# A change to a kernel

A Trainium2 kernel in Tile for eight cores. Each change is traced through the code before it is run; then its result is given, and at the end why.

## The inputs

From the reference program:

~~~python
kernel_name = 'mk_prb_d1_jaxref_r4_14a4fa'
~~~

The reference program's inputs, by name, type and shape, before any split over the cores:

~~~text
L0_attn_x: bfloat16 [1, 4096, 256]
L0_attn_in_proj_w: bfloat16 [1024, 256]
L0_attn_conv_w: bfloat16 [512, 1, 4]
L0_attn_conv_b: bfloat16 [512]
L0_attn_x_proj_w: bfloat16 [544, 512]
L0_attn_dt_proj_w: bfloat16 [512, 512]
L0_attn_dt_proj_b: bfloat16 [512]
L0_attn_A_log: bfloat16 [512, 16]
L0_attn_D: bfloat16 [512]
L0_attn_out_proj_w: bfloat16 [256, 512]
L0_ffn_gate_w: bfloat16 [256, 8]
L0_ffn_w1: bfloat16 [8, 256, 1024]
L0_ffn_w2: bfloat16 [8, 1024, 256]
~~~

## The kernel

This version passes the check below. Lines that stand in the diff are not repeated here, as marked.

~~~python
import concourse.bass as bass
import concourse.tile as tile
from concourse import mybir
from concourse.expressions import smax
BF = mybir.dt.bfloat16
F32 = mybir.dt.float32
ALU = mybir.AluOpType
ACT = mybir.ActivationFunctionType
GROUPS = [list(range(8))]
NCH = 4
# ... lines 11 to 16 stand in the diff
    nc = tc.nc
    x = ins["L0_attn_x"]
    w_in = ins["L0_attn_in_proj_w"]
    w_conv = ins["L0_attn_conv_w"]
    b_conv = ins["L0_attn_conv_b"]
    w_xp = ins["L0_attn_x_proj_w"]
    w_dt = ins["L0_attn_dt_proj_w"]
    b_dt = ins["L0_attn_dt_proj_b"]
    a_log = ins["L0_attn_A_log"]
    d_vec = ins["L0_attn_D"]
    w_out = ins["L0_attn_out_proj_w"]
    w_gate = ins["L0_ffn_gate_w"]
    w1 = ins["L0_ffn_w1"]
    w2 = ins["L0_ffn_w2"]
    out = outs[0]
    pid = nc.partition_id()
    bc_dram = [nc.dram_tensor(f"bc_dram{j}", [32, CT], BF) for j in range(NCH)]
    with (
        tc.sbuf_pool(name="const", bufs=1) as cp,
# ... lines 36 to 168 stand in the diff
        xact = cp.tile([128, 4, NCH, 128], BF, name="xact")
        zs = cp.tile([128, 4, NCH, 128], BF, name="zs")
# ... lines 171 to 205 stand in the diff
            with tc.collective(replica_groups=GROUPS, shared_outs=[rx[:], bc_dram[j][:, :]], sems=2) as cc:
                n = cc.remote_dma_broadcast_einops(bc_dram[j][:, :], bcs[j][:], remote_sem=cc.sems[0],
                                                   repeat="R s t -> S s (R t)")
                cc.wait_inc(cc.sems[0], n, acquire=[bc_dram[j][:, :]])
                n = 0
                for c in range(2):
                    n += cc.remote_dma_broadcast_einops(
# ... lines 213 to 335 stand in the diff
        def stage_c(j):
            gt = wp.tile([128, 4, 128], BF, name="gt", bufs=2)
            nc.vector.tensor_tensor(out=gt[:], in0=y_rx[j][:], in1=zs[:, :, j, :], op=ALU.mult)
            nc.vector.tensor_tensor(out=gt[:], in0=gt[:], in1=dxz[:, :, j, :], op=ALU.add)
# ... lines 340 to 396 stand in the diff
~~~

## The check

Each version is built for the chip and then run in the instruction-level simulator with its race detector on. The run must end, and the outputs must be finite and agree with the reference within bounds. A version can fail by a data race, a semaphore race, a deadlock, NaN or inf, wrong values, a read of memory that it has not written, or a refusal by the build. The simulator fills memory that was never written with NaN and refuses most reads of bytes that still belong to an earlier tile. Tile gives a tile its slot at its first write; tiles of one tag take their slots in the order in which the code first writes them, while other ready work may be reordered; a deadlock over slots is found when the kernel is built.

## Change 1, to the kernel above

~~~diff
--- before.py
+++ after.py
@@ -11,6 +11,7 @@
 CT = 1024
 NPAIR = 8
 NE = 8
+NWARM = 10
 def input_shard_spec():
     return {}
 def kernel(tc, ins, outs):
@@ -36,133 +37,40 @@
         tc.sbuf_pool(name="work", bufs=2) as wp,
         tc.psum_pool(name="psum", bufs=2) as pp,
     ):
-        def pa(shape, dt=F32):
-            return pp.tile(shape, dt, tag="pa", bufs=3, name="pa")
         xt = cp.tile([128, NCH, 256], BF, name="xt")
         xh = cp.tile([12, 256], BF, name="xh")
-        nc.sync.dma_start(out=xt[:, 0, :], in_=x[0, bass.ds(pid * 128, 128), :])
-        nc.sync.dma_start(out=xh[0:3, :], in_=x[0, bass.ds(smax(pid * 128 - 3, 0), 3), :])
-        for j in range(1, NCH):
-            nc.sync.dma_start(out=xh[3 * j:3 * j + 3, :], in_=x[0, bass.ds(pid * 128 + (CT * j - 3), 3), :])
         win_n = wp.tile([128, 8, 256], BF, name="win_n", bufs=1)
-        wiv = w_in[:, :].rearrange("(a p) k -> p a k", p=128)
-        nc.sync.dma_start(out=win_n[:, 0:4, :], in_=wiv[:, 0:4, :])
         cw = cp.tile([128, 4, 4], BF, name="cw")
         cb = cp.tile([128, 4], BF, name="cb")
         dtb = cp.tile([128, 4], BF, name="dtb")
         dv = cp.tile([128, 4], BF, name="dv")
-        nc.sync.dma_start(out=cw[:], in_=w_conv[:, 0, :].rearrange("(a p) k -> p a k", p=128))
         wnat = wp.tile([128, 2, 4, 512], BF, name="wnat", tag="hT", bufs=2)
         wxp_n = wnat[:, 0]
         wdt_n = wnat[:, 1]
         wxb_n = wp.tile([32, 512], BF, name="wxb_n", bufs=1)
-        nc.sync.dma_start(out=wdt_n, in_=w_dt[:, :].rearrange("(a p) k -> p a k", p=128))
-        nc.sync.dma_start(out=wxp_n, in_=w_xp[0:512, :].rearrange("(a p) k -> p a k", p=128))
-        nc.sync.dma_start(out=wxb_n[:], in_=w_xp[512:544, :])
-        nc.sync.dma_start(out=cb[:], in_=b_conv[:].rearrange("(a p) -> p a", p=128))
-        nc.sync.dma_start(out=dtb[:], in_=b_dt[:].rearrange("(a p) -> p a", p=128))
         al = cp.tile([128, 8], BF, name="al")
-        for c in range(2):
-            for a in range(4):
-                nc.sync.dma_start(
-                    out=al[64 * c + 16 * a:64 * c + 16 * a + 16, :],
-                    in_=a_log[bass.ds(pid * 16 + 128 * a, 16), 8 * c:8 * c + 8],
-                )
-        for j in range(1, NCH):
-            nc.sync.dma_start(out=xt[:, j, :], in_=x[0, bass.ds(pid * 128 + CT * j, 128), :])
-        nc.sync.dma_start(out=win_n[:, 4:8, :], in_=wiv[:, 4:8, :])
-        nc.sync.dma_start(out=dv[:], in_=d_vec[:].rearrange("(a p) -> p a", p=128))
         gw = cp.tile([128, 2, NE], BF, name="gw")
-        nc.sync.dma_start(out=gw[:], in_=w_gate[:, :].rearrange("(k p) e -> p k e", p=128))
         wout_n = wp.tile([128, 2, 512], BF, name="wout_n", bufs=1)
-        nc.sync.dma_start(out=wout_n[:], in_=w_out[:, :].rearrange("(a p) k -> p a k", p=128))
         ident = cp.tile([128, 128], BF, name="ident")
-        ones = cp.tile([128, 128], BF, name="ones")
-        nc.vector.memset(ones[:], 1.0)
-        nc.gpsimd.affine_select(out=ident[:], in_=ones[:], pattern=[[-1, 128]], compare_op=ALU.is_equal,
-                                fill=0.0, base=0, channel_multiplier=1)
+        ones = cp.tile([128, 256], BF, name="ones")
         sel = cp.tile([128, 2, 128], BF, name="sel")
-        nc.gpsimd.memset(sel[:], 0.0)
-        for h in range(2):
-            for c in range(2):
-                nc.gpsimd.tensor_copy(sel[64 * c:64 * c + 64, h, 64 * h:64 * h + 64],
-                                      ident[64 * c:64 * c + 64, 64 * c:64 * c + 64])
         hm = cp.tile([12, 8], F32, name="hm")
-        nc.gpsimd.memset(hm[:], 1.0)
-        nc.gpsimd.memset(hm[0:3, 0:1], 0.0)
         mhalf = cp.tile([128, 1], F32, name="mhalf")
-        nc.vector.memset(mhalf[:], -0.5)
         mv = cp.tile([128, NCH, 2], F32, name="mv")
         rstd = cp.tile([128, NCH], F32, name="rstd")
         xn = cp.tile([128, NCH, 256], BF, name="xn")
         xhn = cp.tile([12, 256], BF, name="xhn")
-        def layernorm(src, m_v, r_s, dst, P, mask=None):
-            st = wp.tile([128, 6], F32, name="st", bufs=3)
-            nc.vector.bn_stats(out=st[0:P, :], in_=src)
-            nc.vector.bn_aggr(out=m_v, in_=st[0:P, :])
-            nc.vector.tensor_scalar_add(st[0:P, 0:1], m_v[:, 1:2], 1e-5)
-            nc.gpsimd.tensor_tensor(out=r_s, in0=st[0:P, 0:1], in1=mhalf[0:P, :], op=ALU.pow)
-            if mask is not None:
-                nc.vector.tensor_tensor(out=r_s, in0=r_s, in1=mask, op=ALU.mult)
-            nc.vector.tensor_scalar(out=dst, in0=src, scalar1=m_v[:, 0:1], scalar2=r_s, op0=ALU.subtract, op1=ALU.mult)
         hmv = cp.tile([12, 2], F32, name="hmv")
         hrs = cp.tile([12, 1], F32, name="hrs")
-        layernorm(xt[:, 0, :], mv[:, 0, :], rstd[:, 0:1], xn[:, 0, :], 128)
-        layernorm(xh[:], hmv[:], hrs[:], xhn[:], 12, mask=hm[:, bass.ds(pid, 1)])
         xnT = cp.tile([128, 2, NCH, 131], BF, name="xnT")
-        def transpose_to(dst, src_list, rows=128, eng=None):
-            n = len(src_list)
-            ps = pp.tile([128, n, 128], BF, tag="pa", bufs=3, name="pt")
-            for i, s in enumerate(src_list):
-                nc.tensor.transpose(ps[:, i, 0:rows], s, ident[0:rows, 0:rows])
-            if eng == "act":
-                nc.scalar.copy(out=dst, in_=ps[:, :, 0:rows])
-            else:
-                nc.vector.tensor_copy(dst, ps[:, :, 0:rows])
         winT = cp.tile([128, 2, 1024], BF, name="winT")
-        for k in range(2):
-            transpose_to(winT[:, k, 0:512].rearrange("p (a q) -> p a q", a=4),
-                         [win_n[:, a, 128 * k:128 * k + 128] for a in range(4)], eng="act" if k else None)
-        transpose_to(xnT[:, :, 0, 3:131], [xn[:, 0, 128 * k:128 * k + 128] for k in range(2)])
-        hps = pp.tile([128, 2, 12], BF, tag="pa", bufs=3, name="hps")
-        for k in range(2):
-            nc.tensor.transpose(hps[:, k, :], xhn[:, 128 * k:128 * k + 128], ident[0:12, 0:12])
-        for k in range(2):
-            nc.vector.tensor_copy(xnT[:, k, :, 0:3], hps[:, k, :].rearrange("p (j t) -> p j t", j=NCH))
-        cwf = cp.tile([128, 4, 4], F32, name="cwf")
-        nc.vector.tensor_copy(cwf[:], cw[:])
-        cbf = cp.tile([128, 4], F32, name="cbf")
-        nc.vector.tensor_copy(cbf[:], cb[:])
-        dtbf = cp.tile([128, 4], F32, name="dtbf")
-        nc.vector.tensor_copy(dtbf[:], dtb[:])
-        dvf = cp.tile([128, 4], F32, name="dvf")
-        nc.vector.tensor_copy(dvf[:], dv[:])
         dcw = cp.tile([128, 4, 4, 128], BF, name="dcw")
         dcb = cp.tile([128, 4, 128], BF, name="dcb")
         ddt = cp.tile([128, 4, 128], BF, name="ddt")
-        for a in range(4):
-            for k in range(4):
-                nc.vector.tensor_scalar_mul(dcw[:, a, k, :], ident[:], cwf[:, a, k:k + 1])
-            nc.vector.tensor_scalar_mul(dcb[:, a, :], ident[:], cbf[:, a:a + 1])
-            nc.vector.tensor_scalar_mul(ddt[:, a, :], ident[:], dtbf[:, a:a + 1])
+        dvf = cp.tile([128, 4], F32, name="dvf")
         wdtT = cp.tile([128, 4, 512], BF, name="wdtT")
         wxbT = cp.tile([128, 4, 128], BF, name="wxbT")
         wcT = cp.tile([128, 4, 512], BF, name="wcT")
-        def prep_dt():
-            nc.gpsimd.memset(wxbT[:], 0.0)
-            for k in range(4):
-                transpose_to(wdtT[:, k, :].rearrange("p (a q) -> p a q", a=4),
-                             [wdt_n[:, a, 128 * k:128 * k + 128] for a in range(4)], eng="act" if k % 2 else None)
-            transpose_to(wxbT[:, :, 0:32], [wxb_n[:, 128 * k:128 * k + 128] for k in range(4)], rows=32)
-            for m in range(4):
-                ps = pa([128, 512])
-                for e in range(4):
-                    nc.tensor.matmul(ps[:], lhsT=wxp_n[:, e, 128 * m:128 * m + 128], rhs=wdtT[:, e, :],
-                                     start=(e == 0), stop=(e == 3))
-                if m % 2:
-                    nc.scalar.copy(out=wcT[:, m, :], in_=ps[:])
-                else:
-                    nc.vector.tensor_copy(wcT[:, m, :], ps[:])
         afl = cp.tile([128, 8], F32, name="afl")
         nega = cp.tile([128, 8], F32, name="nega")
         xin = cp.tile([128, 4, NCH, 131], BF, name="xin")
@@ -171,35 +79,160 @@
         tx = [cp.tile([128, 4, 2, 128], BF, name=f"tx{j}") for j in range(NCH)]
         bcs = [cp.tile([32, 128], BF, name=f"bcs{j}") for j in range(NCH)]
         rxs = [None] * NCH
-        def stage_a1(j):
+        xT = cp.tile([128, 2, NCH, 128], BF, name="xT")
+        comb = cp.tile([128, NCH, NE], F32, name="comb")
+        acc = cp.tile([128, NCH, 256], F32, name="acc")
+        woutT = cp.tile([128, 4, 256], BF, name="woutT")
+        dxz = cp.tile([128, 4, NCH, 128], BF, name="dxz")
+        wts = {}
+        hts = {}
+        ats = {}
+        bcb = {}
+        vs = {}
+        gs_ = {}
+        hprev = [None] * NPAIR
+        yps = [None] * NCH
+        y_rx = [None] * NCH
+        def copy(eng, out, in_):
+            if eng == "act":
+                nc.scalar.copy(out=out, in_=in_)
+            else:
+                nc.vector.tensor_copy(out, in_)
+        def h1(shape, dt=F32):
+            return pp.tile(shape, dt, tag="h1", bufs=2, name="h1")
+        def o2(shape, dt=F32):
+            return pp.tile(shape, dt, tag="o2", bufs=2, name="o2")
+        def pa(shape, dt=F32):
+            return pp.tile(shape, dt, tag="pa", bufs=1, name="pa")
+        def loads():
+            wiv = w_in[:, :].rearrange("(a p) k -> p a k", p=128)
+            nc.scalar.dma_start(out=win_n[:, 0:4, :], in_=wiv[:, 0:4, :])
+            nc.sync.dma_start(out=xt[:, 0, :], in_=x[0, bass.ds(pid * 128, 128), :])
+            nc.sync.dma_start(out=xh[0:3, :], in_=x[0, bass.ds(smax(pid * 128 - 3, 0), 3), :])
+            nc.scalar.dma_start(out=wdt_n, in_=w_dt[:, :].rearrange("(a p) k -> p a k", p=128))
+            for j in range(1, NCH):
+                nc.sync.dma_start(out=xh[3 * j:3 * j + 3, :], in_=x[0, bass.ds(pid * 128 + (CT * j - 3), 3), :])
+            nc.scalar.dma_start(out=wxp_n, in_=w_xp[0:512, :].rearrange("(a p) k -> p a k", p=128))
+            nc.sync.dma_start(out=cw[:], in_=w_conv[:, 0, :].rearrange("(a p) k -> p a k", p=128))
+            nc.sync.dma_start(out=cb[:], in_=b_conv[:].rearrange("(a p) -> p a", p=128))
+            nc.sync.dma_start(out=wxb_n[:], in_=w_xp[512:544, :])
+            nc.sync.dma_start(out=dtb[:], in_=b_dt[:].rearrange("(a p) -> p a", p=128))
+            av = a_log[:, :].rearrange("(a t) s -> a t s", a=4)
+            for c in range(2):
+                for a in range(4):
+                    nc.sync.dma_start(out=al[64 * c + 16 * a:64 * c + 16 * a + 16, :],
+                                      in_=a_log[bass.ds(pid * 16 + 128 * a, 16), 8 * c:8 * c + 8])
+            nc.sync.dma_start(out=xt[:, 1:4, :],
+                              in_=x[0, :, :].rearrange("(j t) d -> t j d", j=4)[bass.ds(pid * 128, 128), 1:4, :])
+            nc.sync.dma_start(out=win_n[:, 4:8, :], in_=wiv[:, 4:8, :])
+            nc.sync.dma_start(out=gw[:], in_=w_gate[:, :].rearrange("(k p) e -> p k e", p=128))
+            nc.sync.dma_start(out=dv[:], in_=d_vec[:].rearrange("(a p) -> p a", p=128))
+            nc.sync.dma_start(out=wout_n[:], in_=w_out[:, :].rearrange("(a p) k -> p a k", p=128))
+        def load_w1(e):
+            a1 = wp.tile([128, 2, 1024], BF, name="w1s", bufs=2)
+            nc.sync.dma_start(out=a1[:], in_=w1[e, :, :].rearrange("(k p) f -> p k f", p=128))
+            wts[1, e] = a1
+        def load_w2(e):
+            a2 = wp.tile([128, 8, 256], BF, name="w2s", bufs=2)
+            nc.sync.dma_start(out=a2[:], in_=w2[e, :, :].rearrange("(f p) d -> p f d", p=128))
+            wts[2, e] = a2
+        def constants():
+            nc.vector.memset(ones[:], 1.0)
+            nc.vector.memset(mhalf[:], -0.5)
+            nc.gpsimd.affine_select(out=ident[:], in_=ones[:, 0:128], pattern=[[-1, 128]], compare_op=ALU.is_equal,
+                                    fill=0.0, base=0, channel_multiplier=1)
+            nc.gpsimd.memset(hm[:], 1.0)
+            nc.gpsimd.memset(hm[0:3, 0:1], 0.0)
+            wps = pa([128, 256])
+            for _ in range(NWARM):
+                nc.tensor.matmul(wps[:], lhsT=ones[:, 0:128], rhs=ones[:], start=True, stop=True)
+        def constants2():
+            nc.gpsimd.memset(wxbT[:], 0.0)
+            nc.gpsimd.memset(sel[:], 0.0)
             for h in range(2):
-                ps = pa([128, 2, 131])
+                for c in range(2):
+                    nc.gpsimd.tensor_copy(sel[64 * c:64 * c + 64, h, 64 * h:64 * h + 64],
+                                          ident[64 * c:64 * c + 64, 64 * c:64 * c + 64])
+        def ln_a(src, m_v, r_s, P):
+            st = wp.tile([128, 6], F32, name="st", bufs=5)
+            nc.vector.bn_stats(out=st[0:P, :], in_=src)
+            nc.vector.bn_aggr(out=m_v, in_=st[0:P, :])
+            nc.vector.tensor_scalar_add(st[0:P, 0:1], m_v[:, 1:2], 1e-5)
+            nc.gpsimd.tensor_tensor(out=r_s, in0=st[0:P, 0:1], in1=mhalf[0:P, :], op=ALU.pow)
+        def ln_b(src, m_v, r_s, dst, mask=None):
+            if mask is not None:
+                nc.vector.tensor_tensor(out=r_s, in0=r_s, in1=mask, op=ALU.mult)
+            nc.vector.tensor_scalar(out=dst, in0=src, scalar1=m_v[:, 0:1], scalar2=r_s, op0=ALU.subtract, op1=ALU.mult)
+        def lna(j):
+            ln_a(xt[:, j, :], mv[:, j, :], rstd[:, j:j + 1], 128)
+        def lnb(j):
+            ln_b(xt[:, j, :], mv[:, j, :], rstd[:, j:j + 1], xn[:, j, :])
+        def transpose_to(dst, src_list, pool, rows=128, eng="dve"):
+            n = len(src_list)
+            ps = pool([128, n, 128], BF)
+            for i, s in enumerate(src_list):
+                nc.tensor.transpose(ps[:, i, 0:rows], s, ident[0:rows, 0:rows])
+            copy(eng, dst, ps[:, :, 0:rows])
+        def win_T(k, half, pool, eng):
+            transpose_to(winT[:, k, 512 * half:512 * half + 512].rearrange("p (a q) -> p a q", a=4),
+                         [win_n[:, 4 * half + a, 128 * k:128 * k + 128] for a in range(4)], pool, eng=eng)
+        def xn_T(j, pool, eng):
+            transpose_to(xnT[:, :, j, 3:131], [xn[:, j, 128 * k:128 * k + 128] for k in range(2)], pool, eng=eng)
+        def halo_T(pool):
+            hps = pool([128, 2, 12], BF)
+            for k in range(2):
+                nc.tensor.transpose(hps[:, k, :], xhn[:, 128 * k:128 * k + 128], ident[0:12, 0:12])
+            nc.vector.tensor_copy(xnT[:, :, :, 0:3], hps[:].rearrange("p k (j t) -> p k j t", j=NCH))
+        def diags():
+            idb = ident[:].unsqueeze(1).to_broadcast([128, 16, 128])
+            nc.vector.tensor_tensor(out=dcw[:].rearrange("p a k q -> p (a k) q"), in0=idb,
+                                    in1=cw[:].rearrange("p a k -> p (a k)").unsqueeze(2).to_broadcast([128, 16, 128]),
+                                    op=ALU.mult)
+        def diags2():
+            idb = ident[:].unsqueeze(1).to_broadcast([128, 4, 128])
+            for d, s in ((dcb, cb), (ddt, dtb)):
+                nc.vector.tensor_tensor(out=d[:], in0=idb, in1=s[:].unsqueeze(2).to_broadcast([128, 4, 128]),
+                                        op=ALU.mult)
+        def wdt_T(k, pool, eng):
+            transpose_to(wdtT[:, k, :].rearrange("p (a q) -> p a q", a=4),
+                         [wdt_n[:, a, 128 * k:128 * k + 128] for a in range(4)], pool, eng=eng)
+        def combine(m, pool, eng):
+            ps = pool([128, 512])
+            for e in range(4):
+                nc.tensor.matmul(ps[:], lhsT=wxp_n[:, e, 128 * m:128 * m + 128], rhs=wdtT[:, e, :],
+                                 start=(e == 0), stop=(e == 3))
+            copy(eng, wcT[:, m, :], ps[:])
+        def in_proj(j, pool, engs):
+            for h in range(2):
+                ps = pool([128, 2, 131])
                 for aa in range(2):
                     a = 2 * h + aa
                     for k in range(2):
                         nc.tensor.matmul(ps[:, aa, :], lhsT=winT[:, k, 128 * a:128 * a + 128], rhs=xnT[:, k, j, :],
                                          start=(k == 0), stop=(k == 1))
-                nc.vector.tensor_copy(xin[:, 2 * h:2 * h + 2, j, :], ps[:])
-            ps = pa([128, 4, 128])
+                copy(engs[h], xin[:, 2 * h:2 * h + 2, j, :], ps[:])
+        def conv(j, pool):
+            ps = pool([128, 4, 128])
             for a in range(4):
+                nc.tensor.matmul(ps[:, a, :], lhsT=dcb[:, a, :], rhs=ones[:, 0:128], start=True, stop=False)
                 for k in range(4):
                     nc.tensor.matmul(ps[:, a, :], lhsT=dcw[:, a, k, :], rhs=xin[:, a, j, k:k + 128],
-                                     start=(k == 0), stop=False)
-                nc.tensor.matmul(ps[:, a, :], lhsT=dcb[:, a, :], rhs=ones[:], start=False, stop=True)
+                                     start=False, stop=(k == 3))
             nc.scalar.activation(out=xact[:, :, j, :], in_=ps[:], func=ACT.Silu)
-        def stage_a2(j):
-            ps = pa([128, 4, 128])
+        def bcproj(j, pool, eng):
+            ps2 = pool([128, 128])
+            for m in range(4):
+                nc.tensor.matmul(ps2[:], lhsT=wxbT[:, m, :], rhs=xact[:, m, j, :], start=(m == 0), stop=(m == 3))
+            copy(eng, bcs[j][:], ps2[0:32, :])
+        def delta(j, pool):
+            ps = pool([128, 4, 128])
             for a in range(4):
+                nc.tensor.matmul(ps[:, a, :], lhsT=ddt[:, a, :], rhs=ones[:, 0:128], start=True, stop=False)
                 for m in range(4):
                     nc.tensor.matmul(ps[:, a, :], lhsT=wcT[:, m, 128 * a:128 * a + 128], rhs=xact[:, m, j, :],
-                                     start=(m == 0), stop=False)
-                nc.tensor.matmul(ps[:, a, :], lhsT=ddt[:, a, :], rhs=ones[:], start=False, stop=True)
+                                     start=False, stop=(m == 3))
             nc.scalar.activation(out=tx[j][:, :, 0, :], in_=ps[:], func=ACT.Softplus)
             nc.vector.tensor_tensor(out=tx[j][:, :, 1, :], in0=tx[j][:, :, 0, :], in1=xact[:, :, j, :], op=ALU.mult)
-            ps2 = pa([128, 128])
-            for m in range(4):
-                nc.tensor.matmul(ps2[:], lhsT=wxbT[:, m, :], rhs=xact[:, m, j, :], start=(m == 0), stop=(m == 3))
-            nc.vector.tensor_copy(bcs[j][:], ps2[0:32, :])
         def exchange(j):
             rx = wp.tile([128, 8, 2, 128], BF, name="rx", bufs=2)
             rxs[j] = rx
@@ -213,123 +246,117 @@
                         rx[64 * c:64 * c + 64], tx[j][:], remote_sem=cc.sems[1],
                         rearrange="R (S i) a b t -> S (a i) R b t", sizes=dict(i=16))
                 cc.wait_inc(cc.sems[1], n, acquire=[rx[:]])
-        def stage_z(j):
-            ps = pa([128, 4, 128])
+        def zproj(j, pool):
+            ps = pool([128, 4, 128])
             for a in range(4):
                 for k in range(2):
                     nc.tensor.matmul(ps[:, a, :], lhsT=winT[:, k, 512 + 128 * a:512 + 128 * a + 128],
                                      rhs=xnT[:, k, j, 3:131], start=(k == 0), stop=(k == 1))
             nc.scalar.activation(out=zs[:, :, j, :], in_=ps[:], func=ACT.Silu)
-        hprev = [None] * NPAIR
-        ats = {}
-        def exps(j):
-            for p in range(NPAIR):
-                at = wp.tile([128, CT], F32, name="at", bufs=8)
-                nc.scalar.activation(out=at[:].rearrange("p (r t) -> p r t", r=8), in_=rxs[j][:, :, 0, :],
-                                     func=ACT.Exp, scale=nega[:, p:p + 1])
-                ats[j, p] = at
-        y_rx = [None] * NCH
-        def scan(j):
-            yps = pp.tile([128, 512], F32, tag="y", bufs=1, name="yps")
-            for p in range(NPAIR):
-                bb = wp.tile([128, CT], BF, name="bb", bufs=4)
-                cb_ = wp.tile([128, CT], BF, name="cbt", bufs=4)
-                for c in range(2):
-                    r = 8 * c + p
-                    nc.sync.dma_start(out=bb[64 * c:64 * c + 64, :], in_=bc_dram[j][r, :].partition_broadcast(64))
-                    nc.sync.dma_start(out=cb_[64 * c:64 * c + 64, :],
-                                      in_=bc_dram[j][16 + r, :].partition_broadcast(64))
-                v = wp.tile([128, CT], BF, name="v", bufs=3)
-                ve = nc.gpsimd if p % 8 != 0 else nc.vector
-                ve.tensor_tensor(out=v[:].rearrange("p (r t) -> p r t", r=8), in0=rxs[j][:, :, 1, :],
-                                 in1=bb[:].rearrange("p (r t) -> p r t", r=8), op=ALU.mult)
-                h = wp.tile([128, CT], BF, name="h", bufs=10)
-                init = 0.0 if j == 0 else hprev[p][:, CT - 1:CT]
-                nc.vector.tensor_tensor_scan(out=h[:], data0=ats[j, p][:], data1=v[:], initial=init,
-                                             op0=ALU.mult, op1=ALU.add)
-                hprev[p] = h
-                g = wp.tile([128, CT], BF, name="g", bufs=3)
-                ge = nc.gpsimd if p % 4 == 2 else nc.vector
-                ge.tensor_tensor(out=g[:], in0=h[:], in1=cb_[:], op=ALU.mult)
-                for hh in range(2):
-                    nc.tensor.matmul(yps[:], lhsT=sel[:, hh, :], rhs=g[:, 512 * hh:512 * hh + 512],
-                                     start=(p == 0 and hh == 0), stop=(p == NPAIR - 1 and hh == 1))
+        def exp_(j, p):
+            at = wp.tile([128, CT], F32, name="at", bufs=8)
+            nc.scalar.activation(out=at[:].rearrange("p (r t) -> p r t", r=8), in_=rxs[j][:, :, 0, :],
+                                 func=ACT.Exp, scale=nega[:, p:p + 1])
+            ats[j, p] = at
+        def bcast(i):
+            j, p = divmod(i, NPAIR)
+            t = wp.tile([128, 2, CT], BF, name="bcb", bufs=4)
+            for c in range(2):
+                for m in range(2):
+                    r = 16 * m + 8 * c + p
+                    nc.sync.dma_start(out=t[64 * c:64 * c + 64, m, :], in_=bc_dram[j][r, :].partition_broadcast(64))
+            bcb[i] = t
+        def vmul(i, eng):
+            j, p = divmod(i, NPAIR)
+            v = wp.tile([128, CT], BF, name="v", bufs=3)
+            eng.tensor_tensor(out=v[:].rearrange("p (r t) -> p r t", r=8), in0=rxs[j][:, :, 1, :],
+                              in1=bcb[i][:, 0, :].rearrange("p (r t) -> p r t", r=8), op=ALU.mult)
+            vs[i] = v
+        def scan(i):
+            j, p = divmod(i, NPAIR)
+            h = wp.tile([128, CT], BF, name="h", bufs=10)
+            init = 0.0 if j == 0 else hprev[p][:, CT - 1:CT]
+            nc.vector.tensor_tensor_scan(out=h[:], data0=ats[j, p][:], data1=vs[i][:], initial=init,
+                                         op0=ALU.mult, op1=ALU.add)
+            hprev[p] = h
+        def gmul(i, eng):
+            p = i % NPAIR
+            g = wp.tile([128, CT], BF, name="g", bufs=3)
+            eng.tensor_tensor(out=g[:], in0=hprev[p][:], in1=bcb[i][:, 1, :], op=ALU.mult)
+            gs_[i] = g
+        def ymm(i, first, last):
+            j = i // NPAIR
+            if first:
+                yps[j] = pp.tile([128, 512], F32, tag="y", bufs=1, name="yps")
+            for hh in range(2):
+                nc.tensor.matmul(yps[j][:], lhsT=sel[:, hh, :], rhs=gs_[i][:, 512 * hh:512 * hh + 512],
+                                 start=(first and hh == 0), stop=(last and hh == 1))
+        ytxs = {}
+        def yevac(j, engs):
             ytx = wp.tile([64, CT], BF, name="ytx", bufs=2)
             for hh in range(2):
-                nc.vector.tensor_copy(ytx[:, 512 * hh:512 * hh + 512], yps[64 * hh:64 * hh + 64, :])
+                copy(engs[hh], ytx[:, 512 * hh:512 * hh + 512], yps[j][64 * hh:64 * hh + 64, :])
+            ytxs[j] = ytx
+        def ysend(j):
             yr = cp.tile([128, 4, 128], BF, name=f"yr{j}")
             y_rx[j] = yr
             with tc.collective(replica_groups=GROUPS, shared_outs=[yr[:]], sems=1) as cc:
-                n = cc.remote_dma_broadcast_einops(yr[:], ytx[:], remote_sem=cc.sems[0],
+                n = cc.remote_dma_broadcast_einops(yr[:], ytxs[j][:], remote_sem=cc.sems[0],
                                                    rearrange="R (a i) (S t) -> S (R i) a t", sizes=dict(i=16))
                 cc.wait_inc(cc.sems[0], n, acquire=[yr[:]])
-        xT = cp.tile([128, 2, NCH, 128], BF, name="xT")
-        comb = cp.tile([128, NCH, NE], F32, name="comb")
-        acc = cp.tile([128, NCH, 256], F32, name="acc")
-        def gating():
+        lo = wp.tile([128, NCH, NE], F32, name="lo", bufs=1)
+        mk = wp.tile([128, NCH, NE], F32, name="mk", bufs=1)
+        def gating_a(pool, eng):
             for j in range(NCH):
-                transpose_to(xT[:, :, j, :], [xt[:, j, 128 * k:128 * k + 128] for k in range(2)])
-            gs = pa([128, NE])
+                transpose_to(xT[:, :, j, :], [xt[:, j, 128 * k:128 * k + 128] for k in range(2)], pool, eng=eng)
+        def gating_b(pool):
+            lg = pool([128, NCH + 1, NE])
             for k in range(2):
-                nc.tensor.matmul(gs[:], lhsT=ones[:], rhs=gw[:, k, :], start=(k == 0), stop=(k == 1))
-            gss = wp.tile([128, NE], F32, name="gss", bufs=1)
-            nc.vector.tensor_copy(gss[:], gs[:])
-            lg = pa([128, NCH, NE])
+                nc.tensor.matmul(lg[:, NCH, :], lhsT=ones[:, 0:128], rhs=gw[:, k, :], start=(k == 0), stop=(k == 1))
             for j in range(NCH):
                 for k in range(2):
                     nc.tensor.matmul(lg[:, j, :], lhsT=xT[:, k, j, :], rhs=gw[:, k, :], start=(k == 0), stop=(k == 1))
-            nm = wp.tile([128, NCH], F32, name="nm", bufs=1)
-            nc.vector.tensor_scalar_mul(nm[:], mv[:, :, 0], -1.0)
-            lo = wp.tile([128, NCH, NE], F32, name="lo", bufs=1)
             m8 = wp.tile([128, NCH, 8], F32, name="m8", bufs=1)
-            mk = wp.tile([128, NCH, NE], F32, name="mk", bufs=1)
+            bc = [128, NCH, NE]
+            nc.vector.tensor_tensor(out=lo[:], in0=lg[:, NCH:NCH + 1, :].to_broadcast(bc),
+                                    in1=mv[:, :, 0:1].to_broadcast(bc), op=ALU.mult)
+            nc.vector.tensor_tensor(out=lo[:], in0=lg[:, 0:NCH, :], in1=lo[:], op=ALU.subtract)
+            nc.vector.tensor_tensor(out=lo[:], in0=lo[:], in1=rstd[:].unsqueeze(2).to_broadcast(bc), op=ALU.mult)
+            for j in range(NCH):
+                nc.vector.max(out=m8[:, j, :], in_=lo[:, j, :])
+            nc.vector.tensor_tensor(out=mk[:], in0=lo[:], in1=m8[:, :, 1:2].to_broadcast(bc), op=ALU.is_ge)
+            nc.vector.tensor_tensor(out=lo[:], in0=lo[:], in1=m8[:, :, 0:1].to_broadcast(bc), op=ALU.subtract)
+        def gating_c():
+            bc = [128, NCH, NE]
             sm = wp.tile([128, NCH], F32, name="sm", bufs=1)
-            for j in range(NCH):
-                nc.vector.scalar_tensor_tensor(out=lo[:, j, :], in0=gss[:], scalar=nm[:, j:j + 1], in1=lg[:, j, :],
-                                               op0=ALU.mult, op1=ALU.add)
-                nc.vector.tensor_scalar_mul(lo[:, j, :], lo[:, j, :], rstd[:, j:j + 1])
-                nc.vector.max(out=m8[:, j, :], in_=lo[:, j, :])
-                nc.vector.tensor_scalar(out=mk[:, j, :], in0=lo[:, j, :], scalar1=m8[:, j, 1:2], scalar2=None,
-                                        op0=ALU.is_ge)
-                nc.vector.tensor_scalar(out=lo[:, j, :], in0=lo[:, j, :], scalar1=m8[:, j, 0:1], scalar2=None,
-                                        op0=ALU.subtract)
             nc.scalar.activation(out=lo[:], in_=lo[:], func=ACT.Exp)
             nc.vector.tensor_tensor(out=lo[:], in0=lo[:], in1=mk[:], op=ALU.mult)
             nc.vector.reduce_sum(out=sm[:], in_=lo[:], axis=mybir.AxisListType.X)
             nc.vector.reciprocal(out=sm[:], in_=sm[:])
-            for j in range(NCH):
-                nc.vector.tensor_scalar_mul(comb[:, j, :], lo[:, j, :], sm[:, j:j + 1])
-        wts = {}
-        def load_expert(e):
-            a1 = wp.tile([128, 2, 1024], BF, name="w1s", bufs=2)
-            a2 = wp.tile([128, 8, 256], BF, name="w2s", bufs=2)
-            nc.sync.dma_start(out=a1[:], in_=w1[e, :, :].rearrange("(k p) f -> p k f", p=128))
-            nc.sync.dma_start(out=a2[:], in_=w2[e, :, :].rearrange("(f p) d -> p f d", p=128))
-            wts[e] = (a1, a2)
-        def expert(e):
-            a1, a2 = wts[e]
-            hT = wp.tile([128, 8, 512], BF, name="hT", tag="hT", bufs=2)
+            nc.vector.tensor_tensor(out=comb[:], in0=lo[:], in1=sm[:].unsqueeze(2).to_broadcast(bc), op=ALU.mult)
+        def unit_h(e, q):
+            if q == 0:
+                hts[e] = wp.tile([128, 8, 512], BF, name="hT", tag="hT", bufs=2)
+            ps = h1([128, 2, 512])
+            for f2 in range(2):
+                f = 2 * q + f2
+                for k in range(2):
+                    nc.tensor.matmul(ps[:, f2, :], lhsT=wts[1, e][:, k, 128 * f:128 * f + 128], rhs=xnT[:, k, :, 3:131],
+                                     start=(k == 0), stop=(k == 1))
+            nc.scalar.activation(out=hts[e][:, 2 * q:2 * q + 2, :], in_=ps[:], func=ACT.Gelu_apprx_tanh)
+        def unit_o(e, j):
+            ps = o2([128, 256])
             for f in range(8):
-                ps = pp.tile([128, NCH, 128], F32, tag="h1", bufs=2, name="h1")
-                for k in range(2):
-                    nc.tensor.matmul(ps[:], lhsT=a1[:, k, 128 * f:128 * f + 128], rhs=xnT[:, k, :, 3:131],
-                                     start=(k == 0), stop=(k == 1))
-                nc.scalar.activation(out=hT[:, f, :].rearrange("p (j t) -> p j t", j=NCH), in_=ps[:],
-                                     func=ACT.Gelu_apprx_tanh)
-            for j in range(NCH):
-                ps = pp.tile([128, 256], F32, tag="o2", bufs=2, name="o2")
-                for f in range(8):
-                    nc.tensor.matmul(ps[:], lhsT=hT[:, f, 128 * j:128 * j + 128], rhs=a2[:, f, :],
-                                     start=(f == 0), stop=(f == 7))
-                prev = xt[:, j, :] if e == 0 else acc[:, j, :]
-                nc.vector.scalar_tensor_tensor(out=acc[:, j, :], in0=ps[:], scalar=comb[:, j, e:e + 1], in1=prev,
-                                               op0=ALU.mult, op1=ALU.add)
-        woutT = cp.tile([128, 4, 256], BF, name="woutT")
-        dxz = cp.tile([128, 4, NCH, 128], BF, name="dxz")
-        def prep_out():
+                nc.tensor.matmul(ps[:], lhsT=hts[e][:, f, 128 * j:128 * j + 128], rhs=wts[2, e][:, f, :],
+                                 start=(f == 0), stop=(f == 7))
+            prev = xt[:, j, :] if e == 0 else acc[:, j, :]
+            nc.vector.scalar_tensor_tensor(out=acc[:, j, :], in0=ps[:], scalar=comb[:, j, e:e + 1], in1=prev,
+                                           op0=ALU.mult, op1=ALU.add)
+        def prep_out(pool, eng):
             for k in range(4):
                 transpose_to(woutT[:, k, :].rearrange("p (a q) -> p a q", a=2),
-                             [wout_n[:, a, 128 * k:128 * k + 128] for a in range(2)])
+                             [wout_n[:, a, 128 * k:128 * k + 128] for a in range(2)], pool, eng=eng)
+        def prep_dxz():
             for a in range(4):
                 nc.vector.scalar_tensor_tensor(out=dxz[:, a, :, :], in0=xact[:, a, :, :], scalar=dvf[:, a:a + 1],
                                                in1=zs[:, a, :, :], op0=ALU.mult, op1=ALU.mult)
@@ -340,57 +367,129 @@
             ps = pa([128, 256])
             for a in range(4):
                 nc.tensor.matmul(ps[:], lhsT=gt[:, a, :], rhs=woutT[:, a, :], start=(a == 0), stop=(a == 3))
+            nc.vector.tensor_tensor(out=acc[:, j, :], in0=ps[:], in1=acc[:, j, :], op=ALU.add)
+        def final(j):
             otx = wp.tile([128, 256], BF, name="otx", bufs=2)
-            nc.vector.tensor_tensor(out=otx[:], in0=ps[:], in1=acc[:, j, :], op=ALU.add)
+            nc.scalar.copy(out=otx[:], in_=acc[:, j, :])
             orx = wp.tile([128, 8, 256], BF, name="orx", bufs=2)
             with tc.collective(replica_groups=GROUPS, shared_outs=[orx[:]], sems=1) as cc:
                 n = cc.remote_dma_broadcast_einops(orx[:], otx[:], remote_sem=cc.sems[0], repeat="R p d -> S p R d")
                 cc.wait_inc(cc.sems[0], n, acquire=[orx[:]])
             nc.sync.dma_start(out=out[0, CT * j:CT * j + CT, :].rearrange("(r p) d -> p r d", p=128), in_=orx[:])
-        with tc.manual_schedule(engines={mybir.EngineType.Activation}):
+        V, P_ = nc.vector, nc.gpsimd
+        with tc.manual_schedule():
+            loads()
+            constants()
+            lna(0)
+            ln_a(xh[:], hmv[:], hrs[:], 12)
+            lnb(0)
+            ln_b(xh[:], hmv[:], hrs[:], xhn[:], mask=hm[:, bass.ds(pid, 1)])
+            constants2()
+            win_T(0, 0, o2, "act")
+            win_T(1, 0, o2, "act")
+            xn_T(0, h1, "dve")
+            halo_T(h1)
+            for k in range(4):
+                wdt_T(k, o2, "act")
+            diags()
+            in_proj(0, h1, ("dve", "dve"))
+            diags2()
+            combine(0, o2, "act")
+            combine(1, o2, "dve")
+            conv(0, h1)
+            transpose_to(wxbT[:, :, 0:32], [wxb_n[:, 128 * k:128 * k + 128] for k in range(4)], pa, rows=32)
+            combine(2, o2, "dve")
+            combine(3, o2, "dve")
+            bcproj(0, pa, "dve")
+            delta(0, h1)
+            exchange(0)
             nc.scalar.activation(out=afl[:], in_=al[:], func=ACT.Exp)
             nc.vector.tensor_scalar_mul(nega[:], afl[:], -1.0)
-            prep_dt()
-            stage_a1(0)
-            stage_a2(0)
-            exchange(0)
-            exps(0)
+            load_w1(0)
+            load_w2(0)
+            nc.vector.tensor_copy(dvf[:], dv[:])
             for j in range(1, NCH):
-                layernorm(xt[:, j, :], mv[:, j, :], rstd[:, j:j + 1], xn[:, j, :], 128)
-                transpose_to(xnT[:, :, j, 3:131], [xn[:, j, 128 * k:128 * k + 128] for k in range(2)])
-            for k in range(2):
-                transpose_to(winT[:, k, 512:1024].rearrange("p (a q) -> p a q", a=4),
-                             [win_n[:, 4 + a, 128 * k:128 * k + 128] for a in range(4)])
-            gating()
+                lna(j)
             for j in range(1, NCH):
-                stage_a1(j)
+                lnb(j)
+                xn_T(j, o2, "dve")
+            for j in (1, 2):
+                in_proj(j, h1, ("dve", "dve"))
+                conv(j, h1)
+            gating_a(o2, "dve")
+            for i in range(3):
+                bcast(i)
+            for p in range(NPAIR):
+                exp_(0, p)
+            gating_b(pa)
+            vmul(0, V)
+            vmul(1, V)
+            F = {}
+            def at(i, *fs):
+                F.setdefault(i, []).extend(fs)
+            L = lambda f, *a: (lambda: f(*a))
+            at(0, L(gating_c), L(in_proj, 3, h1, ("dve", "dve")), L(conv, 3, h1))
+            at(1, L(win_T, 0, 1, o2, "dve"), L(win_T, 1, 1, o2, "dve"))
+            at(2, L(zproj, 0, h1), L(zproj, 1, h1))
+            at(3, L(zproj, 2, h1), L(zproj, 3, h1))
+            at(3, L(bcproj, 1, pa, "dve"), L(delta, 1, h1))
+            at(4, L(bcproj, 2, pa, "dve"), L(delta, 2, h1), L(bcproj, 3, pa, "dve"), L(delta, 3, h1))
+            at(5, L(exchange, 1), L(load_w1, 1), L(load_w2, 1))
+            at(5, L(unit_h, 0, 0), L(unit_h, 0, 1))
+            at(6, L(unit_h, 0, 2), L(unit_h, 0, 3), L(prep_out, o2, "dve"))
+            at(7, *[L(exp_, 1, p) for p in range(6)])
+            at(7, L(unit_o, 0, 0), L(unit_o, 0, 1))
+            at(8, L(unit_o, 0, 2), L(unit_o, 0, 3), L(load_w1, 2), L(load_w2, 2), L(prep_dxz))
+            sched = [(8, (1, 2)), (16, (3, 4)), (24, (5, 6, 7))]
+            for b, es in sched:
+                j = b // 8
+                at(b, L(exp_, j, 6), L(exp_, j, 7))
+                at(b + 1, L(yevac, j - 1, ("act", "act")), L(ysend, j - 1))
+                if j < 3:
+                    at(b + 2, L(exchange, j + 1))
+                hu = [(e, q) for e in es for q in range(4)]
+                e0, e1 = es[0], es[1]
+                for k in range(4):
+                    at(b + 1 + k, L(unit_h, *hu[2 * k]), L(unit_h, *hu[2 * k + 1]))
+                ou = [(e, q) for e in es[:2] for q in range(4)]
+                for k in range(4):
+                    at(b + 5 + k, L(unit_o, *ou[2 * k]), L(unit_o, *ou[2 * k + 1]))
+                for n, e in enumerate((es[1] + 1, es[1] + 2)):
+                    if e < NE:
+                        at(b + 5 + n, L(load_w1, e))
+                        at(b + 7 + 2 * n, L(load_w2, e))
+                if j < 3:
+                    at(b + 6, *[L(exp_, j + 1, p) for p in range(3)])
+                    at(b + 7, *[L(exp_, j + 1, p) for p in range(3, 6)])
+            pend = []
+            gpool = (2, 5)
+            for i in range(32):
+                j, p = divmod(i, NPAIR)
+                if i + 3 < 32:
+                    bcast(i + 3)
+                if i + 2 < 32:
+                    vmul(i + 2, P_)
+                scan(i)
+                gp = p in gpool
+                gmul(i, P_ if gp else V)
+                pend.append((i + (2 if gp else 1), i))
+                rdy = sorted(t for t in pend if t[0] <= i)
+                if rdy:
+                    pend = [t for t in pend if t[0] > i]
+                    for _, q in rdy:
+                        ymm(q, q % 8 == 0, q % 8 == 7)
+                for f in F.get(i, []):
+                    f()
+            ymm(31, False, True)
+            yevac(3, ("act", "dve"))
+            ysend(3)
+            for i in sorted(k for k in F if k >= 32):
+                for f in F[i]:
+                    f()
+            for q in range(4):
+                unit_h(7, q)
+            for q in range(4):
+                unit_o(7, q)
             for j in range(NCH):
-                stage_z(j)
-            for j in range(1, NCH):
-                stage_a2(j)
-            load_expert(0)
-            scan(0)
-            exchange(1)
-            load_expert(1)
-            expert(0)
-            exps(1)
-            prep_out()
-            scan(1)
-            exchange(2)
-            for e in (1, 2):
-                load_expert(e + 1)
-                expert(e)
-            exps(2)
-            scan(2)
-            exchange(3)
-            for e in (3, 4, 5):
-                load_expert(e + 1)
-                expert(e)
-            exps(3)
-            load_expert(7)
-            for e in (6, 7):
-                expert(e)
-            for j in range(NCH - 1):
                 stage_c(j)
-            scan(3)
-            stage_c(3)
+                final(j)
~~~

### Trace

1. Hunks in order.
 - Constants: `NWARM = 10` is added.
 - Setup: loads, LayerNorm, transposes and weight preparation become functions. `ones` grows to [128,256]; `pa` goes to bufs=1; `h1` and `o2` become general PSUM pools.
 - Stages: `stage_a1/a2` split into `in_proj`, `conv`, `bcproj` and `delta`. The fp32 copies `cwf`, `cbf` and `dtbf` go.
 - Scan: `exps` becomes `exp_`, and `scan` splits into `bcast`, `vmul`, `scan`, `gmul`, `ymm`, `yevac` and `ysend`. `bb` and `cbt` merge into `bcb` [128,2,CT], bufs=4.
 - Experts: `unit_h` uses two-bank PSUM tiles; `unit_o` and the gating are vectorised.
 - Output: `stage_c` adds into `acc`, and `final` casts and sends.
 - Driver: `tc.manual_schedule()` for every engine, with a table `F` of work run at the end of each of 32 trips.

2. PSUM space. `h1` is at most [128,2,512] fp32 = 4096 bytes = 2 banks, times 2 = 4. `o2` takes 2, `pa` 1, `y` 1. The total is 8 of 8 banks. Each matmul output, for example `ps[:, f2, :]`, is at most 512 fp32 and stays in one bank. Space closes exactly.

3. Accumulation bits in `conv`. For each `a`, the group opens with the `dcb` matmul (`start=True`) and closes at `k == 3` before the next `a` begins. The Trainium skill's PSUM page says that a first matmul clears the bits of the whole bank but not the data. The finished columns of an earlier `a` receive no later addition, so they stay. `delta`, `in_proj` and the `lg` groups of `gating_b` also run one after another. Nothing is lost here.

4. New operands. `diags` multiplies `ident` by `cw`, both broadcast SBUF views, into `dcw` on the vector engine. `gating_b` has one PSUM input (`lg`) and one SBUF input in each instruction. `vmul` and `gmul` on gpsimd touch SBUF only. `ones` is memset before the warm matmuls, and `ident` is made before any transpose. `wxbT` is zeroed in `constants2` before its transpose fills columns 0:32. `dvf` is copied from the loaded `dv` before `prep_dxz` at trip 8. No illegal operand appears.

5. Could tag `hT` (2 slots) lock up? `wnat` takes the first and `hts[0]` the second at trip 5. `hts[1]` at trip 9 takes the slot of `wnat`, last read by `combine(3)` before the loop. `hts[2]` at trip 11 needs `unit_o(0,3)`, at trip 8. `hts[3]` at 17 needs `unit_o(1,3)` at 14; `hts[4]` at 19 needs 16; `hts[5]` at 25 needs 22; `hts[6]` at 27 needs 24; `hts[7]` after the loop needs 30. Every release is earlier in program order.

6. Weights, 2 slots per tag. `load_w1(2)` and `load_w2(2)` stand at trip 8 after `unit_o(0,2)` and `unit_o(0,3)` in the same list. `load_w2(3)` at 15 follows `unit_o(1,3)` at 14. `load_w2(4)` at 17 follows 16; `load_w2(6)` at 25 follows 24; `load_w2(7)` at 31 follows 30. Each load also precedes its use, for example `load_w1(3)` at 13 and `unit_h(3,0)` at 17. This closes.

7. Tag `at`, 8 slots: `exp_(1,0..5)` at the end of trip 7 needs scans 0..5, all done. `exp_(2,0..2)` at 14 needs scans 8..10, and `exp_(2,6)` at 16 needs scan 14. `rx`, 2 slots: `exchange(2)` at trip 10 needs the readers of `rxs[0]`, the last being `vmul(7)` at trip 5. `exchange(3)` at 18 needs `vmul(15)` at 13. All earlier.

8. Tag `y`, one slot: `gmul(8)` puts (9, 8) into `pend`, so `ymm(8, True, ...)` runs in trip 9 before `yevac(0)`, which stands in `F[9]`. Is that a cycle? `ymm(8)` on the tensor queue waits for the two ACT copies of `yevac(0)`. Those copies need `ymm(7)`, issued at trip 8, and earlier ACT work such as `exp_(1,7)`, which does not need `ymm(8)`. `yevac(0)` is also first in `F[9]`, before the Gelu work of `unit_h(1,0)`. The queues differ, so the wait can be met if the manual order is kept per engine.

9. Tag `g`, 3 slots: `gmul(5)` needs `ymm(2)`; (4, 2) is drained at trip 4. `bcb`, 4 slots: `bcast(8)` in trip 5 reuses the slot of `bcb[4]`, last read by `gmul(4)` in trip 4. No lock there.

10. Who writes the bytes that `bcast` reads? It reads `bc_dram[j][r, :]`, and only `exchange(j)` writes `bc_dram[j]`. First trips: `bcast(0..2)` and trips 0..4 (`bcast(3..7)`) have j=0, and `exchange(0)` precedes the loop. Later chunks: `bcast(16)` falls in trip 13, after `exchange(2)` at 10; `bcast(24)` falls in trip 21, after `exchange(3)` at 18.

11. Chunk 1: in trip 5, `if i + 3 < 32: bcast(i + 3)` calls `bcast(8)`, and `divmod(8, 8)` gives j=1, p=0. It reads rows 0, 8, 16 and 24 of `bc_dram[1]`. The table has `at(5, L(exchange, 1), L(load_w1, 1), L(load_w2, 1))`, and `for f in F.get(i, [])` is the last statement of the trip. So the four DMAs are coded before `exchange(1)`. Dependencies follow program order: the read finds no earlier writer, and the later exchange becomes a write after the read. No other line fills `bc_dram[1]`.

12. Does anything delay that read past the exchange? Its waits are the `bcb[4]` slot, its place on the sync queue and the previous DMA on its completion semaphore. `exchange(1)` also lists `bc_dram[j][:, :]` in `shared_outs`, so it orders itself behind the read rather than before it. `bcast(9)` in trip 6 comes after the exchange and is sound, so only pair p=0 of chunk 1 is affected. `vmul(8)` in trip 6 multiplies by those rows, and `scan(8)` carries the result on.

13. Weighing: slots, banks and weights close, and the `y` slot in step 8 is the only remaining doubt at build time. The read of `bc_dram[1]` before any write is fixed by program order on every schedule. The rows hold the NaN fill, so the same fault could also be reported as NaN at `vmul(8)`; its root is the read of unwritten DRAM. The forecast is a failure on a read of memory never written.

Verdict before the run: it reads memory that it has not written, or goes out of bounds (chance of passing: 5 in 100).

### Result

The version produced NaN or inf.

~~~text
concourse.bass_interp.WorkerFailure: Worker process crashed during simulation: 1 (exit code 1), 2 (exit code 1), 3 (exit code 1), 4 (exit code 1), 5 (exit code 1), 6 (exit code 1), 7 (exit code 1), 8 (exit code 1)
Worker 1 raised bass_rust.NonfiniteError: bc_dram1 has 65536 nan elements, 100%
(The other workers' errors are in this exception's `raised`, and on stderr.)
~~~

## Trying a fix

Step 11 found this: `bcast(8)` in trip 5 reads `bc_dram[1]` before `exchange(1)` is coded. The 65536 NaN elements of `bc_dram1` are one broadcast row, 64 partitions times `CT` = 1024. A repair must code `exchange(1)` before trip 5; trip 4 follows `bcproj(1)` and `delta(1)`.

~~~diff
--- before.py
+++ after.py
@@ -435,5 +435,6 @@
             at(3, L(bcproj, 1, pa, "dve"), L(delta, 1, h1))
             at(4, L(bcproj, 2, pa, "dve"), L(delta, 2, h1), L(bcproj, 3, pa, "dve"), L(delta, 3, h1))
-            at(5, L(exchange, 1), L(load_w1, 1), L(load_w2, 1))
+            at(4, L(exchange, 1))
+            at(5, L(load_w1, 1), L(load_w2, 1))
             at(5, L(unit_h, 0, 0), L(unit_h, 0, 1))
             at(6, L(unit_h, 0, 2), L(unit_h, 0, 3), L(prep_out, o2, "dve"))
~~~

`exchange(1)` now stands at the end of trip 4, so `bcast(8)` in trip 5 finds its writer and waits for the announced count. `rxs[1]` takes the second, unused `rx` slot, and `bcs[1]` and `tx[1]` are made in trip 3, so no cycle appears. Chunks 2 and 3 already exchange at trips 10 and 18, before trips 13 and 21. The remaining risk is a later fault that the NaN hid, such as a race around the `y` slot. Chance of passing: 85 in 100.

The patched version passed the check.

The pass confirms the order fault: with `exchange(1)` in `F[4]`, `bcast(8)` follows its writer. The patch cures it, and the only order it changes is that `exchange(1)` is coded a trip earlier than in change 1; chunks 2 and 3 need no mending. "A repair must code `exchange(1)` before trip 5" is too strict: before `bcast(8)` is enough, and a later `bcast(8)` would also serve. The patched version was not run on a chip.

## Why change 1 failed

Of this core's accesses to the buffers in `acquire=`, `cc.wait_inc` holds only the later ones, a fact settled from the tools' source. A read coded before the exchange is therefore not held by that count. Before the change, `exchange(1)` stood between `scan(0)` and `scan(1)`, and each scan's own loop issued its chunk's reads, so no read could run ahead of its exchange.

On a chip the same program order would feed stale DRAM bytes through `vmul(8)` into `scan(8)`, and through `hprev[0]` into later chunks: harm (not run).

The trace in hindsight. Step 11 decided the case, by placing `bcast(8)` ahead of `exchange(1)` inside trip 5; step 12 rightly found no wait that could delay the read.

Step 13 forecast a read of memory never written and kept NaN "at `vmul(8)`" as the alternative. The run did report NaN, but it named the DRAM buffer, with the element count of one broadcast row, so the check stopped at a DMA of `bcast(8)` and not at `vmul(8)`.

The bank, slot and trip counts of steps 2 and 5 to 11 recount correctly. Step 8 left a doubt, "if the manual order is kept per engine". The patched version keeps `ymm(8)` before `yevac(0)` on the one `y` slot and passed, so that is no fault under this check.

Step 4 overstates one point, "one PSUM input (`lg`) and one SBUF input in each instruction". In `gating_b` only the first two vector instructions read `lg`, and the later ones read SBUF alone. None has two PSUM inputs, so its conclusion stands.

Step 1 is wrong in one point of its survey, "`unit_o` and the gating are vectorised". Only the gating is: `unit_o` keeps the eight matmuls and the one `scalar_tensor_tensor` per `j` of the old `expert` loop. Nothing in the forecast rests on it.

To carry over. When a loop is rewritten to prefetch several trips ahead and the producer sits in a per-trip work table, find the first prefetch that crosses into each new chunk and check that the exchange filling that chunk's buffer is coded earlier, counting whether table work runs at the start or the end of the trip.
